# A change to a kernel

A Trainium2 kernel in raw Bass. Each change is traced through the code before it is run; then its result is given, and at the end why.

## The inputs

The reference program's inputs, by name, type and shape:

~~~text
L0_attn_hidden_states: float32 [1, 1024, 512]
L0_attn_wq: float32 [512, 6144]
L0_attn_wkv: float32 [512, 8256]
L0_attn_wo: float32 [4096, 512]
L0_ffn_W_gate: float32 [512, 8]
L0_ffn_b_gate: float32 [8]
L0_ffn_W_e: float32 [8, 512, 512]
L0_ffn_b_e: float32 [8, 512]
L1_attn_in_proj_w: float32 [10304, 512]
L1_attn_conv_weight: float32 [6144, 4]
L1_attn_conv_bias: float32 [6144]
L1_attn_dt_bias: float32 [64]
L1_attn_A_log: float32 [64]
L1_attn_D: float32 [64]
L1_attn_norm_weight: float32 [4096]
L1_attn_out_proj_w: float32 [512, 4096]
L1_ffn_W_up: float32 [512, 512]
L1_ffn_gate_w: float32 [4, 512]
L1_ffn_expert_bias: float32 [4]
L1_ffn_lora_A: float32 [4, 8, 512]
L1_ffn_lora_B: float32 [4, 512, 8]
~~~

## The kernel

This version passes the check below. Parts that the changes do not touch are left out, as marked.

~~~python
import concourse.bass as bass
from concourse import mybir
from contextlib import ExitStack
F32 = mybir.dt.float32
F32R = mybir.dt.float32r
BF16 = mybir.dt.bfloat16
ALU = mybir.AluOpType
ACT = mybir.ActivationFunctionType
AX = mybir.AxisListType
P = 128
D = 512
S = 1024
T = S // P
C = D // P
HALF = 512
EPS = 1e-5
def build(nc, stages, hidden, wq, wkv, wo, w_gate, b_gate, w_e, b_e, in_proj_w, conv_weight, conv_bias,
          dt_bias, a_log, d_skip, norm_weight, out_proj_w, w_up, gate_w, expert_bias, lora_a, lora_b, out):
    whole = ExitStack()
    with whole:
        def sb(stack, name, shape, dtype=F32):
            return stack.enter_context(nc.sbuf_tensor(name, shape, dtype))
        def sem(stack, name):
            return stack.enter_context(nc.semaphore(name))
# ... lines 25 to 27 left out
        ident = sb(whole, "ident", [P, P])
        zero_col = sb(whole, "zero_col", [P, 1])
        ps = whole.enter_context(nc.psum_tensor("ps", [P, 8, HALF], F32))
# ... lines 31 to 36 left out
        with ExitStack() as st:
            x_loaded = sem(st, "x_loaded")
            ident_zeroed = sem(st, "ident_zeroed")
            with nc.Block() as block:
                @block.sync
                def _(sp):
# ... lines 43 to 46 left out
                def _(pool):
                    pool.memset(zero_col[:, :], 0.0)
                    pool.memset(ident[:, :], 0.0).then_inc(ident_zeroed, 1)
# ... lines 50 to 52 left out
        def inverse_root(dve, step, n0, r, root, v, tmp):
            dve.reciprocal(r, root).then_inc(step, 1)
            dve.wait_ge(step, n0 + 1)
            dve.tensor_tensor(tmp, r, r, ALU.mult).then_inc(step, 1)
            dve.wait_ge(step, n0 + 2)
            dve.tensor_tensor(tmp, tmp, v, ALU.mult).then_inc(step, 1)
            dve.wait_ge(step, n0 + 3)
            dve.tensor_scalar(tmp, tmp, -0.5, 1.5, ALU.mult, ALU.add).then_inc(step, 1)
            dve.wait_ge(step, n0 + 4)
            dve.tensor_tensor(r, r, tmp, ALU.mult).then_inc(step, 1)
        def layer_norm(tag):
            with ExitStack() as st:
# ... lines 65 to 79 left out
                with nc.Block() as block:
                    @block.vector
                    def _(dve):
# ... lines 83 to 92 left out
                        for t in range(T):
                            dve.tensor_scalar(xn[:, t, :], x_res[:, t, :], mean_var[:, t, 0:1],
                                              rstd[:, t:t + 1], ALU.subtract, ALU.mult).then_inc(xn_ready, 1)
                        for t in range(T):
                            dve.wait_ge(hi_done, t + 1)
                            cols = slice(t * P, (t + 1) * P)
                            dve.tensor_tensor(xnT_lo[:, :, cols],
                                              ps[:, t % banks, :].rearrange("p (c n) -> p c n", c=C),
                                              xnT_hi[:, :, cols].bitcast(F32), ALU.subtract).then_inc(lo_done, 1)
                    @block.tensor
                    def _(pe):
                        for t in range(T):
# ... lines 105 to 107 left out
                            for c in range(C):
                                last = pe.transpose(ps[:, t % banks, c * P:(c + 1) * P],
                                                    xn[:, t, c * P:(c + 1) * P], ident[:, :])
                            last.then_inc(turned, 1)
                    @block.scalar
                    def _(act):
                        act.wait_ge(var_ready, 1)
                        act.activation(root[:, :], var[:, :], ACT.Sqrt).then_inc(root_ready, 1)
                        for t in range(T):
                            act.wait_ge(turned, t + 1)
                            act.activation(xnT_hi[:, :, t * P:(t + 1) * P],
                                           ps[:, t % banks, :].rearrange("p (c n) -> p c n", c=C),
                                           ACT.Copy).then_inc(hi_done, 1)
        def rank_mask(dve, step, n0, logits, mask, gt, eq, before, E, K, scale):
            shape = [P, T, E, E]
            rival = logits.rearrange("p (t j) -> p t j", j=E).unsqueeze(2).to_broadcast(shape)
            own = logits.rearrange("p (t e) -> p t e", e=E).unsqueeze(3).to_broadcast(shape)
            v = [a.rearrange("p (t e j) -> p t e j", e=E, j=E) for a in (gt, eq)]
            for k, ins in enumerate((
                lambda: dve.tensor_tensor(v[0], rival, own, ALU.is_gt),
                lambda: dve.tensor_tensor(v[1], rival, own, ALU.is_equal),
                lambda: dve.tensor_tensor(v[1], v[1], before.unsqueeze(1).to_broadcast(shape), ALU.mult),
                lambda: dve.tensor_tensor(v[0], v[0], v[1], ALU.add),
                lambda: dve.tensor_reduce(mask, v[0].rearrange("p t e j -> p (t e) j"), AX.X, ALU.add),
                lambda: dve.tensor_scalar(mask, mask, K - 0.5, scale, ALU.is_lt, ALU.mult),
# ... lines 133 to 136 left out
        def experts_ffn(tag):
            E, K, SCALE, RING = 8, 2, 0.25, 4
            with ExitStack() as st:
# ... lines 140 to 154 left out
                before = sb(st, f"before{tag}", [P, E, E])
# ... lines 156 to 173 left out
                with nc.Block() as block:
                    @block.sync
                    def _(sp):
# ... lines 177 to 186 left out
                    def _(pool):
                        pool.sem_inc(w_split, 2)
                        pool.memset(before[:, :, :], 1.0).then_inc(pool_step, 1)
# ... lines 190 to 192 left out
                        pool.affine_select(out=before[:, :, :], in_=before[:, :, :], compare_op=ALU.is_gt, fill=0.0,
# ... lines 194 to 198 left out
                        with pool.Fori(0, E // 2) as i:
                            for k in range(2):
                                pool.wait_ge(w_loaded[k], (i + 1) * 16)
                                pool.wait_ge(y_ready, i * 2 * T + (k + 1) * T)
                                pool.tensor_tensor(w_hi[k][:, :, :], w_raw[:, k, :, :],
                                                   zero_col[:, :].unsqueeze(2).to_broadcast([P, C, D]), ALU.add).then_inc(hi_step, 1)
                                pool.wait_ge(hi_step, i * 2 + (k + 1))
                                pool.tensor_tensor(w_lo[k][:, :, :], w_raw[:, k, :, :], w_hi[k][:, :, :].bitcast(F32),
                                                   ALU.subtract).then_inc(w_split, 1)
                    @block.tensor
                    def _(pe):
                        pe.sem_inc(y_ready, 2 * T)
                        pe.wait_ge(dve_step, 2)
                        for h in range(2):
                            for c in range(C):
                                rhs = xn_cols(c, h * HALF, (h + 1) * HALF)
# ... lines 215 to 217 left out
                        for t in range(T):
                            last = pe.transpose(ps[:, 2, t * E:(t + 1) * E], logitsT[:, t * P:(t + 1) * P],
                                                ident[0:E, 0:E])
# ... lines 221 to 223 left out
                        with pe.Fori(0, E // 2) as i:
                            for k in range(2):
                                pe.wait_ge(w_split, i * 2 + (k + 3))
                                for t in range(T):
                                    n = k * T + t
                                    bank = ps[:, 4 + n % RING, :]
                                    pe.wait_ge(relu_done, i * 2 * T + (n + 1))
                                    for c in range(C):
                                        mm3(pe, bank, xn_cols(c, t * P, (t + 1) * P),
                                            (w_hi[k][:, c, :], w_lo[k][:, c, :]), c == 0, False)
                                    pe.matmul(bank, ones_two[:, :],
# ... lines 235 to 237 left out
                    def _(act):
                        act.sem_inc(relu_done, RING)
                        act.wait_ge(logitsT_ready, 1)
                        act.activation(logitsT[:, :].rearrange("e (h n) -> e h n", h=2), ps[0:E, 0:2, :], ACT.Copy)\
                           .then_inc(logitsT_copied, 1)
                        act.wait_ge(mask_ready, 1)
                        with act.Fori(0, E // 2) as i:
                            for k in range(2):
                                for t in range(T):
# ... lines 247 to 249 left out
                                    act.activation(relu[:, n % 2, :], ps[:, 4 + n % RING, :], ACT.Relu,
# ... lines 251 to 253 left out
                    def _(dve):
                        dve.sem_inc(added, 2)
# ... lines 256 to 258 left out
                        dve.tensor_tensor(g_lo[:, :, :], g_raw[:, :, :], g_hi[:, :, :].bitcast(F32), ALU.subtract)\
# ... lines 260 to 263 left out
                        dve.scalar_tensor_tensor(b_two[:, :, :], b_hi[:, :, :].bitcast(F32), row_neg[:, 0:1],
                                                 b_raw[:, :, :], ALU.mult, ALU.add).then_inc(dve_step, 1)
                        dve.wait_ge(logits_turned, 1)
                        dve.tensor_tensor(logits[:, :].rearrange("p (t e) -> p t e", e=E),
                                          ps[:, 2, 0:T * E].rearrange("p (t e) -> p t e", e=E),
                                          g_bias[:, :].unsqueeze(1).to_broadcast([P, T, E]), ALU.add)\
                           .then_inc(dve_step, 1)
                        n = rank_mask(dve, dve_step, 5, logits[:, :], mask[:, :], gt[:, :], eq[:, :],
                                      before[:, :, :], E, K, SCALE)
                        dve.wait_ge(dve_step, n)
                        dve.sem_inc(mask_ready, 1)
                        with dve.Fori(0, E // 2) as i:
                            for k in range(2):
                                for t in range(T):
                                    n = k * T + t
                                    dve.wait_ge(relu_done, i * 2 * T + (n + 1 + RING))
                                    dve.tensor_tensor(x_res[:, t, :], x_res[:, t, :], relu[:, n % 2, :], ALU.add)\
                                       .then_inc(added, 1)
        def attention(tag):
            H, DN, DQ, HP = 32, 128, 192, 2
            TURNS = H // HP
            SCALE = DQ ** -0.5
            RING = 4
            with ExitStack() as st:
                raw = {k: sb(st, f"a_raw_{k}", [P, 2 * D]) for k in ("q", "k", "v", "o")}
                w = {k: [sb(st, f"a_w{part}_{k}", [P, 2 * D], F32R) for part in ("hi", "lo")] for k in ("q", "k", "v", "o")}
                cols4 = "p (c n) -> p c n"
                wq2, wk2, wv2 = [[a[:, :].rearrange(cols4, c=C) for a in w[k]] for k in ("q", "k", "v")]
                wo2 = [a[:, :].rearrange("p (h n) -> p h n", h=HP) for a in w["o"]]
                qT = [sb(st, f"qT_{part}", [P, HP, S], F32R) for part in ("hi", "lo")]
                kT = [sb(st, f"kT_{part}", [P, HP, S], F32R) for part in ("hi", "lo")]
                V = [sb(st, f"V_{part}", [P, T, HP * DN], F32R) for part in ("hi", "lo")]
                prob = sb(st, "prob", [P, 2, S])
                PT = [sb(st, f"PT_{part}", [P, T, HALF], F32R) for part in ("hi", "lo")]
# ... lines 298 to 305 stand in the diff
                raw_loaded = {k: sem(st, f"a_loaded_{k}") for k in "qkvo"}
                split_done = {k: sem(st, f"a_split_{k}") for k in "qkvo"}
                hi_step = sem(st, "a_hi_step")
                pool_step = sem(st, "a_pool_step")
                consts = sem(st, "a_consts")
                zeroed = sem(st, "a_pt_zeroed")
                bank_full = sem(st, "a_bank_full")
                hi_done = sem(st, "a_hi_done")
                bank_free = sem(st, "a_bank_free")
                scores_full = sem(st, "scores_full")
                shift_ready = sem(st, "shift_ready")
# ... lines 317 to 352 stand in the diff
                        return [(0, n)]
                    return [(0, HALF), (HALF, max(n, HALF + 256))]
                def split_views(step):
                    kind = step[0]
                    if kind == "qk":
                        _, hh, m, h = step
                        dst = qT if m == "q" else kT
                        return (lambda b: b[:, :]), [a[:, hh, h * HALF:(h + 1) * HALF] for a in dst]
# ... lines 361 to 373 stand in the diff
                        sp.wait_ge(consts, 1)
                        wq_v = wq.rearrange("(c p) (h e) -> p c h e", p=P, e=DQ)
                        wk_v = wkv[:, 0:H * DN].rearrange("(c p) (h e) -> p c h e", p=P, e=DN)
                        wv_v = wkv[:, H * DN:2 * H * DN].rearrange("(c p) (h e) -> p c h e", p=P, e=DN)
                        wo_v = wo.rearrange("(h p) n -> p h n", p=DN)
                        with sp.Fori(0, TURNS) as i:
                            for key, src in (("q", wq_v), ("k", wk_v), ("v", wv_v)):
                                sp.wait_ge(split_done[key], i + 1)
                                dst = raw[key][:, :].rearrange("p (c h e) -> p c h e", c=C, h=HP)
                                for c in range(C):
                                    sp.dma_start(dst[:, c], src[:, c, bass.ds(i * HP, HP), 0:DN]).then_inc(raw_loaded[key], 16)
                            sp.wait_ge(split_done["o"], i + 1)
                            sp.dma_start(raw["o"][:, :].rearrange("p (h n) -> p h n", h=HP),
                                         wo_v[:, bass.ds(i * HP, HP), :]).then_inc(raw_loaded["o"], 16)
                    @block.gpsimd
                    def _(pool):
                        for key in "qkvo":
                            pool.sem_inc(split_done[key], 1)
                        pool.memset(later_f[:, :], 0.0).then_inc(pool_step, 1)
                        pool.tensor_copy(ident_bf[:, :], ident[:, :]).then_inc(consts, 1)
# ... lines 394 to 398 left out
                        last_use = {"q": use_of(("qk", 1, "q", 1)), "k": use_of(("qk", 1, "k", 1)),
                                    "v": use_of(("v", 3)), "o": use_of(("wo", T - 1))}
                        with pool.Fori(0, TURNS) as i:
                            for n, key in enumerate("qkvo"):
                                pool.wait_ge(raw_loaded[key], (i + 1) * (16 if key == "o" else 16 * C))
                                pool.wait_ge(bank_full, i * USES + (last_use[key] + 1))
                                hi, lo = w[key]
                                pool.tensor_tensor(hi[:, :], raw[key][:, :], zero_col[:, :].to_broadcast([P, 2 * D]), ALU.add).then_inc(hi_step, 1)
                                pool.wait_ge(hi_step, i * 4 + (n + 1))
                                pool.tensor_tensor(lo[:, :], raw[key][:, :], hi[:, :].bitcast(F32), ALU.subtract)\
                                    .then_inc(split_done[key], 1)
                    @block.tensor
                    def _(pe):
                        pe.sem_inc(bank_full, USES)
                        pe.wait_ge(consts, 2)
                        with pe.Fori(0, TURNS) as i:
                            use = 0
                            for step in steps:
                                kind = step[0]
                                if kind in ring_kinds:
                                    pe.wait_ge(bank_free, i * USES + (use + 1))
                                    bank = ps[:, 4 + use % RING, :]
                                    use += 1
                                if kind == "qk":
                                    _, hh, m, h = step
                                    if hh == 0 and h == 0:
                                        pe.wait_ge(split_done[m], i + 2)
                                    wt = wq2 if m == "q" else wk2
                                    for c in range(C):
                                        last = mm3(pe, bank, [a[:, c, hh * DN:(hh + 1) * DN] for a in wt],
                                                   xn_cols(c, h * HALF, (h + 1) * HALF), c == 0, c == C - 1)
                                elif kind == "v":
                                    if step[1] == 0:
                                        pe.wait_ge(split_done["v"], i + 2)
                                    for k in range(2):
                                        t = 2 * step[1] + k
                                        for c in range(C):
                                            last = mm3(pe, bank[:, k * 256:(k + 1) * 256], xn_cols(c, t * P, (t + 1) * P),
                                                       [a[:, c, :] for a in wv2], c == 0, c == C - 1)
                                elif kind == "s":
                                    u = step[1]
                                    hh, qt = units[u]
                                    pe.wait_ge(exp_done, i * N_UNITS + (u + 1))
                                    if qt == 0:
                                        pe.wait_ge(bank_free, i * USES + (use_of(("qk", hh, "k", 1)) + 1 + RING))
                                    sbank = ps[:, 2 * (u % 2):2 * (u % 2) + 2, :].rearrange("p b n -> p (b n)")
                                    q0 = qt * P
                                    for a, b in pieces(qt):
                                        mm3(pe, sbank[:, a:b], [x[:, hh, q0:q0 + P] for x in qT],
                                            [x[:, hh, a:b] for x in kT], True, False)
                                    last = pe.matmul(sbank[:, q0:q0 + P], ident_bf[:, :], later[:, :],
                                                     start=False, stop=True, skip_group_check=True)
                                    last.then_inc(scores_full, 1)
# ... lines 452 to 461 stand in the diff
                                    pe.wait_ge(bank_free, i * USES + (use_of(tail_step) + 1 + RING))
                                    if (hh, c) == (0, 0):
                                        pe.wait_ge(zeroed, 2)
                                    for k in range(4 * c + 4):
                                        q0 = max(0, k - 4 * c) * P
                                        if k == T - 1:
                                            q0 = 256
                                        last = mm3(pe, bank[:, q0:HALF], [x[:, k, hh * DN:(hh + 1) * DN] for x in V],
                                                   [x[:, k, q0:HALF] for x in PT], k == 0, k == 4 * c + 3)
                                elif kind == "wo":
# ... lines 472 to 478 stand in the diff
                                if kind in ring_kinds:
                                    last.then_inc(bank_full, 1)
                    @block.scalar
                    def _(act):
                        act.sem_inc(exp_done, 2)
                        act.sem_inc(hi_done, SPLITS)
                        with act.Fori(0, TURNS) as i:
# ... lines 486 to 492 stand in the diff
                                    prev = [s for s in steps if s[0] == "t" and s[1] == (u - 2) % N_UNITS][-1]
                                    turn_back = 1 if u < 2 else 0
                                    act.wait_ge(bank_full, i * USES + (use_of(prev) + 1 + (1 - turn_back) * USES))
# ... lines 496 to 506 stand in the diff
                                        _, u, k0, k1 = step
                                        hh, qt = units[u]
                                        if qt % 4 == 0 and k0 == 0:
                                            before = (hh, 0) if qt == 4 else (hh - 1, 1)
                                            if before[0] < 0:
                                                act.wait_ge(bank_full, i * USES + (use_of(("pv", HP - 1, 1)) + 1))
                                            else:
                                                act.wait_ge(bank_full, i * USES + (use_of(("pv", *before)) + 1 + USES))
                                    src, dst = split_views(step)
                                    act.activation(dst[0], src(bank), ACT.Copy).then_inc(hi_done, 1)
# ... lines 517 to 523 stand in the diff
                            use = split = 0
                            for step in steps:
                                kind = step[0]
                                if kind == "s":
                                    u = step[1]
                                    n = (units[u][1] + 1) * P
                                    dve.wait_ge(scores_full, i * N_UNITS + (u + 1))
                                    sbank = ps[:, 2 * (u % 2):2 * (u % 2) + 2, :].rearrange("p b n -> p (b n)")
                                    dve.tensor_reduce(top[:, u % 2:u % 2 + 1], sbank[:, 0:n], AX.X, ALU.max)\
                                       .then_inc(top_found, 1)
# ... lines 534 to 547 stand in the diff
                                    if kind == "wo":
# ... lines 549 to 555 stand in the diff
                                        dve.tensor_tensor(dst[1], src(bank), dst[0].bitcast(F32), ALU.subtract)\
                                           .then_inc(bank_free, 1)
        def lora_ffn(tag):
            E, R, SCALE = 4, 8, 1.0
            ER = E * R
            GA = E + ER
            RING = 4
            with ExitStack() as st:
                up_nat = sb(st, f"up_nat{tag}", [P, C, D])
                ga_nat = sb(st, f"ga_nat{tag}", [GA, D])
                lb_nat = sb(st, f"lb_nat{tag}", [P, C, E, R])
                e_bias = sb(st, f"e_bias{tag}", [P, E])
# ... lines 568 to 575 left out
                before = sb(st, f"before{tag}", [P, E, E])
# ... lines 577 to 590 left out
                SPLITS = [u for u in uses if u[0] in ("ga", "lb", "up", "z")]
                bank_of = {u: ps[:, n % RING, :] for u, n in at.items()}
                def split_of(u):
                    b = bank_of[u]
                    kind, k = u
                    if kind == "ga":
                        return b[:, 0:C * GA].rearrange("p (c n) -> p c n", c=C), [a[:, :, :] for a in gaT]
                    if kind == "lb":
                        return b[0:ER, :], [a[:, :] for a in lbT]
                    if kind == "up":
                        return b, [a[:, k, :] for a in upT]
                    return b[0:ER, :], [a[:, k * HALF:(k + 1) * HALF] for a in zT]
                with nc.Block() as block:
                    @block.sync
                    def _(sp):
# ... lines 606 to 613 left out
                    def _(pool):
                        pool.memset(before[:, :, :], 1.0).then_inc(pool_step, 1)
                        pool.wait_ge(pool_step, 1)
                        pool.affine_select(out=before[:, :, :], in_=before[:, :, :], compare_op=ALU.is_gt, fill=0.0,
# ... lines 618 to 620 left out
                    def _(pe):
                        pe.wait_ge(loaded, 16 * 8)
                        for n, u in enumerate(uses):
                            kind, k = u
                            b = bank_of[u]
                            if n >= RING:
                                pe.wait_ge(free, n - RING + 1)
                            if kind == "ga":
                                for c in range(C):
                                    last = pe.transpose(b[:, c * GA:(c + 1) * GA], ga_nat[:, c * P:(c + 1) * P],
                                                        ident[0:GA, 0:GA])
                            elif kind == "lb":
                                for c in range(C):
                                    last = pe.transpose(b[0:ER, c * P:(c + 1) * P],
                                                        lb_nat[:, c, :, :].rearrange("p e r -> p (e r)"), ident[:, :])
                            elif kind == "up":
                                for o in range(C):
                                    last = pe.transpose(b[:, o * P:(o + 1) * P], up_nat[:, o, k * P:(k + 1) * P],
                                                        ident[:, :])
                            elif kind == "lzT":
                                pe.wait_ge(free, at[("ga", 0)] + 1)
                                for c in range(C):
                                    last = mm3(pe, b[0:GA, :], [a[:, c, :] for a in gaT],
                                               xn_cols(c, k * HALF, (k + 1) * HALF), c == 0, c == C - 1)
                            elif kind == "lz":
                                pe.wait_ge(free, at[("lzT", 1)] + 1)
                                for t in range(T):
                                    last = pe.transpose(b[:, t * GA:(t + 1) * GA], lzT[:, t * P:(t + 1) * P],
                                                        ident[0:GA, 0:GA])
                            elif kind == "z":
                                pe.wait_ge(z_ready, 1)
                                for t in range(4):
                                    last = pe.transpose(b[0:ER, t * P:(t + 1) * P], z[:, 4 * k + t, :], ident[:, :])
# ... lines 654 to 662 left out
                    def _(act):
                        for u in SPLITS:
                            act.wait_ge(full, at[u] + 1)
                            src, dst = split_of(u)
                            act.activation(dst[0], src, ACT.Copy).then_inc(hi_done, 1)
                    @block.vector
                    def _(dve):
                        for n, u in enumerate(uses):
                            kind, k = u
                            b = bank_of[u]
                            if u in SPLITS:
                                dve.wait_ge(hi_done, SPLITS.index(u) + 1)
                                src, dst = split_of(u)
                                dve.tensor_tensor(dst[1], src, dst[0].bitcast(F32), ALU.subtract).then_inc(free, 1)
                            elif kind == "lzT":
                                dve.wait_ge(full, n + 1)
                                dve.tensor_copy(lzT[:, k * HALF:(k + 1) * HALF], b[0:GA, :]).then_inc(free, 1)
                            elif kind == "lz":
# ... lines 681 to 685 left out
                                dve.tensor_tensor(logits[:, :].rearrange("p (t e) -> p t e", e=E), lz[:, :, 0:E],
                                                  e_bias[:, :].unsqueeze(1).to_broadcast([P, T, E]), ALU.add)\
                                   .then_inc(dve_step, 1)
                                dve.wait_ge(pool_step, 2)
                                m = rank_mask(dve, dve_step, 1, logits[:, :], mask[:, :], gt[:, :], eq[:, :],
                                              before[:, :, :], E, 1, SCALE)
                                dve.wait_ge(dve_step, m)
                                dve.tensor_tensor(z[:, :, :].rearrange("p t (e r) -> p t e r", r=R),
                                                  lz[:, :, E:GA].rearrange("p t (e r) -> p t e r", r=R),
                                                  mask[:, :].rearrange("p (t e) -> p t e", e=E).unsqueeze(3)
                                                  .to_broadcast([P, T, E, R]), ALU.mult).then_inc(z_ready, 1)
                            elif kind == "y":
                                dve.wait_ge(full, n + 1)
                                dve.scalar_tensor_tensor(x_res[:, k, :], b, 0.5, x_res[:, k, :], ALU.mult, ALU.add)\
                                   .then_inc(free, 1)
        class Tally:
            def __init__(self, semaphore, per_turn, unit=1):
                self.sem, self.per, self.unit = semaphore, per_turn, unit
            def start(self, eng):
                eng.sem_inc(self.sem, self.per * self.unit)
# ... lines 706 to 710 left out
        def mamba(tag):
            H, PD, N, G, K = 64, 64, 128, 8, 4
# ... lines 713 to 717 left out
            with ExitStack() as st:
# ... lines 719 to 724 left out
                after = sb(st, "after", [P, P])
# ... lines 726 to 730 left out
                with ExitStack() as pre:
# ... lines 732 to 746 left out
                    with nc.Block() as block:
                        @block.sync
                        def _(sp):
# ... lines 750 to 761 left out
                        def _(pool):
# ... lines 763 to 771 left out
                        def _(pe):
                            pe.wait_ge(loaded, 16 * 8)
                            for c in range(C):
                                last = pe.transpose(ps[:, 0, c * H:(c + 1) * H], wdt_nat[:, c * P:(c + 1) * P],
                                                    ident[0:H, 0:H])
                            last.then_inc(pe_step, 1)
                            pe.wait_ge(dve_step, 1)
                            for h in range(2):
                                for c in range(C):
                                    last = mm3(pe, ps[0:H, 1 + h, :], [x[:, c, :] for x in wdtT],
                                               xn_cols(c, h * HALF, (h + 1) * HALF), c == 0, c == C - 1)
# ... lines 783 to 794 left out
                        def _(act):
# ... lines 796 to 810 left out
                        def _(dve):
                            dve.wait_ge(act_step, 1)
                            dve.tensor_tensor(wdtT[1][:, :, :], ps[:, 0, 0:C * H].rearrange("p (c n) -> p c n", c=C),
                                              wdtT[0][:, :, :].bitcast(F32), ALU.subtract).then_inc(dve_step, 1)
# ... lines 815 to 842 left out
                NATS, NB, RING = 14, 4, 4
# ... lines 844 to 855 left out
                E = sb(st, "decay", [P, 2, HG, P])
# ... lines 857 to 865 left out
                steps = [("nat", 0)]
# ... lines 867 to 912 left out
                scaled = Tally(sem(st, "m_scaled"), 2)
# ... lines 914 to 932 left out
                with nc.Block() as block:
                    @block.sync
                    def _(sp):
# ... lines 936 to 950 left out
                    def _(pe):
                        for x in tallies["pe"]:
                            x.start(pe)
                        with pe.Fori(0, G) as i:
                            for s in steps:
# ... lines 956 to 980 left out
                                elif kind == "g":
                                    cols = slice(k * P, (k + 1) * P)
# ... lines 983 to 993 left out
                                elif kind == "y":
# ... lines 995 to 998 left out
                                    for j in range(4):
                                        cols = b[:, j * P:(j + 1) * P]
# ... lines 1001 to 1021 left out
                    def _(act):
                        for x in tallies["act"]:
                            x.start(act)
                        with act.Fori(0, G) as i:
                            for s in steps:
# ... lines 1027 to 1041 left out
                                elif kind == "proj":
                                    j, h = k - 4, s[2]
                                    ct = i * 4 + j if j < 4 else i + (I // P + (j - 4) * G)
                                    cols = slice(h * HALF, (h + 1) * HALF)
# ... lines 1046 to 1069 left out
                                elif kind == "ss":
# ... lines 1071 to 1080 left out
                                    scaled.wait(act, i, k)
# ... lines 1082 to 1084 left out
                    def _(pool):
# ... lines 1086 to 1112 left out
                    def _(dve):
# ... lines 1114 to 1182 left out
        steps = [("f0a", experts_ffn), ("at0", attention), ("f0b", experts_ffn),
# ... lines 1184 to 1187 left out
        with ExitStack() as st:
            stored = sem(st, "out_stored")
            with nc.Block() as block:
                @block.sync
                def _(sp):
# ... lines 1193 to 1199 left out
def kernel(**inputs):
# ... lines 1201 to 1206 left out
    for name in _INS:
        a = _np.ascontiguousarray(inputs[name])
        arrays[f"in_{name}_dram"] = a
        args.append(nc.dram_tensor(f"in_{name}_dram", a.shape, _mybir.dt.from_np(a.dtype), kind="ExternalInput").ap())
# ... lines 1211 to 1214 left out
~~~

## The check

Each version is built for the chip and then run in the instruction-level simulator with its race detector on. The run must end, and the outputs must be finite and agree with the reference within bounds. A version can fail by a data race, a semaphore race, a deadlock, NaN or inf, wrong values, a read of memory that it has not written, or a refusal by the build. The simulator fills memory that was never written with NaN and refuses most reads of bytes that still belong to an earlier tile.

## Change 1, to the kernel above

~~~diff
--- before.py
+++ after.py
@@ -298,8 +298,10 @@
                 oT = [sb(st, f"oT_{part}", [P, HP, S], F32R) for part in ("hi", "lo")]
                 top = sb(st, "row_top", [P, 2])
                 shift = sb(st, "row_shift", [P, 2])
-                total = sb(st, "row_total", [P, 2])
-                share = sb(st, "row_share", [P, 2])
+                total = sb(st, "row_total", [P, 4])
+                share = sb(st, "row_share", [P, 4])
+                share_row = sb(st, "share_row", [P, HALF])
+                o_norm = sb(st, "o_norm", [P, HALF])
                 ident_bf = sb(st, "ident_bf", [P, P], BF16)
                 later_f = sb(st, "later_f", [P, P])
                 later = sb(st, "later_keys", [P, P], BF16)
@@ -317,36 +319,37 @@
                 top_found = sem(st, "top_found")
                 exp_done = sem(st, "exp_done")
                 share_found = sem(st, "share_found")
-                scaled = sem(st, "prob_scaled")
-                steps = [("qk", 0, m, h) for m in "qk" for h in range(2)]
-                steps += [("s", 0), ("v", 0), ("n", 0)]
-                steps += [("qk", 1, m, h) for m in "qk" for h in range(2)] + [("v", k) for k in range(1, 4)]
+                o_scaled = sem(st, "o_scaled")
+                o_hi_done = sem(st, "o_hi_done")
+                o_lo_done = sem(st, "o_lo_done")
                 units = [(hh, qt) for hh in range(HP) for qt in range(T)]
                 N_UNITS = len(units)
-                pending = None
+                head0 = [("qk", 0, m, h) for m in "qk" for h in range(2)]
+                head1 = [("qk", 1, m, h) for m in "qk" for h in range(2)]
+                beside = {0: [("v", 1)], 1: [("v", 2)], 2: [("v", 3)], 3: [], 4: head1[0:1], 5: head1[1:3], 6: head1[3:]}
+                steps = head0 + [("v", 0), ("s", 0), ("e", 0), ("s", 1), ("e", 1)]
+                pending = []
                 for u, (hh, qt) in enumerate(units):
-                    if u + 1 < N_UNITS:
-                        steps.append(("s", u + 1))
+                    steps += beside.get(u, [])
+                    if u + 2 < N_UNITS:
+                        steps.append(("s", u + 2))
                     for k0 in range(0, qt + 1, 4):
                         steps.append(("t", u, k0, min(k0 + 4, qt + 1)))
-                    if u + 1 < N_UNITS:
-                        steps.append(("n", u + 1))
-                    if pending:
-                        steps.append(pending)
-                        pending = None
+                    if u + 2 < N_UNITS:
+                        steps.append(("e", u + 2))
+                    steps += pending
+                    pending = []
                     if qt % 4 == 3:
-                        pending = ("pv", hh, qt // 4)
-                steps.append(pending)
-                steps += [("wo", t) for t in range(T)]
-                ring_kinds = ("qk", "v", "t", "pv", "wo")
+                        pending = [("sh", hh, qt // 4), ("pv", hh, qt // 4), ("ol", hh, qt // 4)]
+                steps += [("wo", t) for t in range(4)] + pending + [("wo", t) for t in range(4, T)]
+                ring_kinds = ("qk", "v", "t", "sh", "pv", "wo")
                 USES = sum(s[0] in ring_kinds for s in steps)
-                SPLITS = sum(s[0] in ("qk", "v", "t", "pv") for s in steps)
+                SPLITS = sum(s[0] in ("qk", "v", "t") for s in steps)
                 assert USES % RING == 0
                 def use_of(step):
                     return [s for s in steps if s[0] in ring_kinds].index(step)
                 def split_of(step):
-                    return [s for s in steps if s[0] in ring_kinds and s[0] != "wo"].index(step)
-                last_pv = {(hh, c): split_of(("pv", hh, c)) for hh in range(HP) for c in range(2)}
+                    return [s for s in steps if s[0] in ("qk", "v", "t")].index(step)
                 def pieces(qt):
                     n = max((qt + 1) * P, 256)
                     if n <= HALF:
@@ -361,13 +364,10 @@
                     if kind == "v":
                         k = step[1]
                         return (lambda b: b[:, :].rearrange("p (t n) -> p t n", t=2)), [a[:, 2 * k:2 * k + 2, :] for a in V]
-                    if kind == "t":
-                        _, u, k0, k1 = step
-                        q0 = (units[u][1] % 4) * P
-                        return (lambda b: b[:, 0:(k1 - k0) * P].rearrange("p (k n) -> p k n", n=P)), \
-                            [a[:, k0:k1, q0:q0 + P] for a in PT]
-                    _, hh, c = step
-                    return (lambda b: b[:, :]), [a[:, hh, c * HALF:(c + 1) * HALF] for a in oT]
+                    _, u, k0, k1 = step
+                    q0 = (units[u][1] % 4) * P
+                    return (lambda b: b[:, 0:(k1 - k0) * P].rearrange("p (k n) -> p k n", n=P)), \
+                        [a[:, k0:k1, q0:q0 + P] for a in PT]
                 with nc.Block() as block:
                     @block.sync
                     def _(sp):
@@ -452,10 +452,16 @@
                                 elif kind == "t":
                                     _, u, k0, k1 = step
                                     if k0 == 0:
-                                        pe.wait_ge(scaled, i * N_UNITS + (u + 1 + 2))
+                                        pe.wait_ge(exp_done, i * N_UNITS + (u + 1 + 2))
                                     for k in range(k0, k1):
                                         last = pe.transpose(bank[:, (k - k0) * P:(k - k0 + 1) * P],
                                                             prob[:, u % 2, k * P:(k + 1) * P], ident[:, :])
+                                elif kind == "sh":
+                                    _, hh, c = step
+                                    pe.wait_ge(share_found, i * N_UNITS + (8 * hh + 4 * c + 4))
+                                    for m in range(4):
+                                        last = pe.transpose(bank[:, m * P:(m + 1) * P],
+                                                            share[:, m:m + 1].to_broadcast([P, P]), ident[:, :])
                                 elif kind == "pv":
                                     _, hh, c = step
                                     tail_step = [s for s in steps if s[0] == "t" and units[s[1]] == (hh, 4 * c + 3)][-1]
@@ -472,7 +478,8 @@
                                     t = step[1]
                                     if t == 0:
                                         pe.wait_ge(split_done["o"], i + 2)
-                                        pe.wait_ge(bank_free, i * USES + (use_of(("pv", HP - 1, 1)) + 1 + RING))
+                                    if t % 4 == 0:
+                                        pe.wait_ge(o_lo_done, i * 4 + (3 + t // 4))
                                     for hh in range(HP):
                                         last = mm3(pe, bank, [x[:, hh, t * P:(t + 1) * P] for x in oT],
                                                    [x[:, hh, :] for x in wo2], hh == 0, hh == HP - 1)
@@ -486,7 +493,7 @@
                             use = 0
                             for step in steps:
                                 kind = step[0]
-                                if kind == "s":
+                                if kind == "e":
                                     u = step[1]
                                     n = (units[u][1] + 1) * P
                                     act.wait_ge(shift_ready, i * N_UNITS + (u + 1))
@@ -496,11 +503,18 @@
                                     sbank = ps[:, 2 * (u % 2):2 * (u % 2) + 2, :].rearrange("p b n -> p (b n)")
                                     act.activation(prob[:, u % 2, 0:n], sbank[:, 0:n], ACT.Exp,
                                                    bias=shift[:, u % 2:u % 2 + 1], scale=SCALE,
-                                                   accum_out=total[:, u % 2:u % 2 + 1]).then_inc(exp_done, 1)
+                                                   accum_out=total[:, u % 4:u % 4 + 1]).then_inc(exp_done, 1)
                                 elif kind in ring_kinds:
                                     bank = ps[:, 4 + use % RING, :]
                                     use += 1
-                                    if kind == "wo":
+                                    if kind == "pv":
+                                        _, hh, c = step
+                                        act.wait_ge(o_scaled, i * 4 + (2 * hh + c + 1))
+                                        if (hh, c) in ((0, 0), (0, 1)):
+                                            act.wait_ge(bank_full, i * USES + (use_of(("wo", 4 * c + 3)) + 1))
+                                        act.activation(oT[0][:, hh, c * HALF:(c + 1) * HALF], o_norm[:, :], ACT.Copy)\
+                                           .then_inc(o_hi_done, 1)
+                                    if kind not in ("qk", "v", "t"):
                                         continue
                                     act.wait_ge(bank_full, i * USES + (use + USES))
                                     if kind == "t":
@@ -517,7 +531,6 @@
                     @block.vector
                     def _(dve):
                         dve.sem_inc(bank_free, RING)
-                        dve.sem_inc(scaled, 2)
                         for part in PT:
                             dve.memset(part[:, T - 1, 256:384].bitcast(F32), 0.0).then_inc(zeroed, 1)
                         with dve.Fori(0, TURNS) as i:
@@ -534,14 +547,12 @@
                                     dve.wait_ge(top_found, i * N_UNITS + (u + 1))
                                     dve.tensor_scalar(shift[:, u % 2:u % 2 + 1], top[:, u % 2:u % 2 + 1], -SCALE, None,
                                                       ALU.mult).then_inc(shift_ready, 1)
-                                elif kind == "n":
-                                    u = step[1]
-                                    n = (units[u][1] + 1) * P
-                                    dve.wait_ge(exp_done, i * N_UNITS + (u + 1 + 2))
-                                    dve.reciprocal(share[:, u % 2:u % 2 + 1], total[:, u % 2:u % 2 + 1]).then_inc(share_found, 1)
-                                    dve.wait_ge(share_found, i * N_UNITS + (u + 1))
-                                    dve.tensor_scalar(prob[:, u % 2, 0:n], prob[:, u % 2, 0:n], share[:, u % 2:u % 2 + 1],
-                                                      None, ALU.mult).then_inc(scaled, 1)
+                                elif kind == "ol":
+                                    _, hh, c = step
+                                    dve.wait_ge(o_hi_done, i * 4 + (2 * hh + c + 1))
+                                    cols = slice(c * HALF, (c + 1) * HALF)
+                                    dve.tensor_tensor(oT[1][:, hh, cols], o_norm[:, :], oT[0][:, hh, cols].bitcast(F32),
+                                                      ALU.subtract).then_inc(o_lo_done, 1)
                                 elif kind in ring_kinds:
                                     bank = ps[:, 4 + use % RING, :]
                                     use += 1
@@ -549,7 +560,24 @@
                                         t = step[1]
                                         dve.wait_ge(bank_full, i * USES + (use + USES))
                                         dve.tensor_tensor(x_res[:, t, :], x_res[:, t, :], bank, ALU.add).then_inc(bank_free, 1)
+                                    elif kind == "sh":
+                                        dve.wait_ge(bank_full, i * USES + (use + USES))
+                                        dve.tensor_copy(share_row[:, :], bank).then_inc(bank_free, 1)
+                                    elif kind == "pv":
+                                        _, hh, c = step
+                                        dve.wait_ge(bank_full, i * USES + (use + USES))
+                                        dve.wait_ge(bank_free, i * USES + (use_of(("sh", hh, c)) + 1 + RING))
+                                        dve.tensor_tensor(o_norm[:, :], bank, share_row[:, :], ALU.mult).then_inc(bank_free, 1)
                                     else:
+                                        if kind == "t" and step[2] == 0:
+                                            _, u, k0, k1 = step
+                                            dve.wait_ge(exp_done, i * N_UNITS + (u + 1 + 2))
+                                            if units[u][1] % 4 == 0:
+                                                before = [x for x in steps if x[0] == "sh" and 8 * x[1] + 4 * x[2] < u]
+                                                dve.wait_ge(bank_full, i * USES + (use_of(before[-1]) + 1 + USES) if before
+                                                            else i * USES + (use_of(("sh", HP - 1, 1)) + 1))
+                                            dve.reciprocal(share[:, units[u][1] % 4:units[u][1] % 4 + 1],
+                                                           total[:, u % 4:u % 4 + 1]).then_inc(share_found, 1)
                                         split += 1
                                         dve.wait_ge(hi_done, i * SPLITS + (split + SPLITS))
                                         src, dst = split_views(step)
~~~

### Trace

1. The diff, hunk by hunk.
 - Buffers: `total` and `share` grow to four columns; `share_row` and `o_norm`, each [P, HALF] fp32, are new.
 - Semaphores and schedule: `scaled` goes; `o_scaled`, `o_hi_done`, `o_lo_done` arrive. Steps gain "e", "sh" and "ol"; "n" goes. USES and SPLITS are redefined.
 - `split_views`: the "pv" view goes.
 - PE: "t" waits on `exp_done`; "sh" transposes a broadcast of `share`; "wo" waits on `o_lo_done`.
 - Scalar: exp moves to "e" and accumulates into `total[:, u % 4]`; "pv" gains a copy `o_norm` -> `oT[0]`.
 - Vector: the start of `scaled` and the "n" body go; "ol" writes `oT[1]`; "sh" copies to `share_row`; "pv" writes `o_norm`; "t" gains the reciprocal.

2. Counts. Ring uses are 8 "qk", 4 "v", 24 "t" (per head four single and four double), 4 "sh", 4 "pv", 8 "wo", so USES = 52, divisible by RING = 4. SPLITS = 8 + 4 + 24 = 36. Scalar starts `hi_done` at 36 and increments only for qk, v and t; vector increments its `split` only in the else branch. First wait is 0 + (1 + 36) = 37 and the last of the turn 72, so these agree.

3. New operands. `share[:, m:m + 1].to_broadcast([P, P])` is an fp32 SBUF operand into an fp32 PSUM transpose with fp32 `ident`. Each of four outputs covers 128 columns, 512 in all, one 2 KiB bank. out[j, q] = share[q], matching "pv" output whose columns are queries. The multiply has one PSUM input and one SBUF input, within the one-PSUM-input rule of the Trainium skill's PSUM page. The growth is about 4 KiB per partition and the total cannot be formed.

4. Score banks and `prob`. Does the two-ahead schedule overwrite scores? `s(0)` and `s(1)` wait for `exp_done` 1 and 2, met by the initial 2. `s(2)` waits for 3, the completion of exp 0, which last reads banks 0 and 1. `e(2)` rewrites `prob[:, 0]`; scalar first waits on `bank_full` for the last transpose of unit 0. Both reuses are covered.

5. Columns of `total`. Exp 4 rewrites column 0, last read by reciprocal 0. Step `s(4)` stands in iteration 2, after `t(0)` on the vector queue. There vector waits for `hi_done`, subtracts, then later waits `scores_full` and `top_found` before signalling `shift_ready` 5. The Trainium skill states strict FIFO for this engine. The reciprocal precedes that whole chain, and exp 4 follows its end.

6. Does the wait before reciprocal 4 hang? Steps at u = 4 are `qk(1,q,0)`, `s(6)`, `t(4,0,4)`, `t(4,4,5)`, `e(6)`, `sh(0,0)`, `pv(0,0)`, `ol(0,0)`. Vector at `t(4,0,4)` has `before = [sh(0,0), ...]` filtered by 0 < 4, thus waits for `bank_full` through `sh(0,0)`. Counting uses: 4 qk, v0 is use 4; v1, t0 are 5, 6; v2, t1 are 7, 8; v3, t2 are 9, 10; t3 is 11; qk is 12; t4 is 13 and 14; sh is 15; pv is 16.
 PE at use 15 needs `bank_free` 16, meaning 12 releases after the initial 4, uses 0 to 11. Vector has made those before it reaches t4; it has also released use 12. `share_found` is 4 after units 0 to 3. PE can issue sh, so vector's wait is satisfied and column 0 is read before it is rewritten.

7. Scalar at `t(4,0,4)` waits for `pv(0,0)` before rewriting PT. PE at use 16 needs `bank_free` 17, 13 releases, through use 12, already made. It also needs the tail t3, use 11: 11 + 1 + 4 = 16, made. So `pv(0,0)` runs and `bank_full` reaches 52 + 17 = 69. Scalar then copies the t4 pieces, vector subtracts them, and scalar performs `e(6)`. No cycle exists up to here.

8. Next, `pv(0,0)`. On scalar:
 `act.wait_ge(o_scaled, i * 4 + (2 * hh + c + 1))`, with i = 0, hh = 0, c = 0, needs `o_scaled` >= 1. Who increments it?
 - The multiply producing `o_norm` is `dve.tensor_tensor(o_norm[:, :], bank, share_row[:, :], ALU.mult).then_inc(bank_free, 1)`: it raises `bank_free` only.
 - "sh" raises `bank_free`, the reciprocal `share_found`, "ol" `o_lo_done`, and the scalar copy `o_hi_done`.
 - Starts printed are `bank_full` on PE, `exp_done` and `hi_done` on scalar, `bank_free` on vector. There is no start for `o_scaled`.
 - `o_scaled` is named in the declaration and in this wait alone. The pool lines 394 to 398 are left out, but the diff leaves them as they were, when the name did not exist.
 So its value stays at 0 and scalar stops here.

9. Consequence. Vector multiplies for `pv(0,0)` after 52 + 17 on `bank_full` and the sh release 15 + 1 + 4 = 20, then enters "ol" and waits for `o_hi_done` >= 1. Its only increment is scalar's copy behind the blocked wait. Vector stops too.
 PE goes on with the u = 5 work until it needs ring releases that vector never makes, or an exponential that scalar never computes. The block cannot end, on every schedule.

10. Remaining places, briefly. "wo" for t = 0 waits for `o_lo_done` 3, and with it stuck at 0 no weight product begins. The first pv also carries a wait for `wo(3)` of the previous turn: in turn 0 its threshold is use + 1 with no added 52, below the start value, hence immediate. A second write of `o_norm` against the earlier "ol" read is never reached. `share_row` is written before its only read, with the explicit `bank_free` wait between.

11. Weighing. Schedule, ring and column reuse close up to the first "pv". The forecast is a hang in turn 0 at scalar's wait on `o_scaled`, a semaphore with no increment. It is certain, and no race or unwritten read was found before it in the printed lines.

Verdict before the run: it deadlocks (chance of passing: 2 in 100).

### Result

The version deadlocked.

~~~text
DeadlockException: Deadlock detected!
simulate(): machine quiescent with 31 timeline(s) still parked — deadlock:
  core 0 I-1230: parked on SemWait { wait: SyncWait { sync_type: semaphore, id: 143, ant_name: Some("a_bank_full"), wait_mode: sem_ge_reg, wait_value: None, wait_reg: Some("Pool_tmp_1227") }, receive_overhead_ns: 35 }
  core 0 I-1636: parked on SemWait { wait: SyncWait { sync_type: semaphore, id: 145, ant_name: Some("a_bank_free"), wait_mode: sem_ge_reg, wait_value: None, wait_reg: Some("PE_tmp_1633") }, receive_overhead_ns: 29 }
  core 0 I-2133: parked on SemWait { wait: SyncWait { sync_type: semaphore, id: 151, ant_name: Some("o_scaled"), wait_mode: sem_ge_reg, wait_value: None, wait_reg: Some("Activation_tmp_2129") }, receive_overhead_ns: 4 }
  core 0 I-2436: parked on SemWait { wait: Sync
~~~

## Trying a fix

Steps 8 and 9 found it: I-2133, Activation, is parked on `o_scaled`, id 143 and 145 being `a_bank_full` and `a_bank_free`; the message is cut at I-2436. The repair needs a signal tied to the multiply, and `bank_free` already carries one per "pv".

~~~diff
--- before.py
+++ after.py
@@ -320,5 +320,4 @@
                 exp_done = sem(st, "exp_done")
                 share_found = sem(st, "share_found")
-                o_scaled = sem(st, "o_scaled")
                 o_hi_done = sem(st, "o_hi_done")
                 o_lo_done = sem(st, "o_lo_done")
@@ -510,5 +509,5 @@
                                     if kind == "pv":
                                         _, hh, c = step
-                                        act.wait_ge(o_scaled, i * 4 + (2 * hh + c + 1))
+                                        act.wait_ge(bank_free, i * USES + (use_of(("pv", hh, c)) + 1 + RING))
                                         if (hh, c) in ((0, 0), (0, 1)):
                                             act.wait_ge(bank_full, i * USES + (use_of(("wo", 4 * c + 3)) + 1))
~~~

For `pv(0,0)` the wait becomes 16 + 1 + 4 = 21, reached when the multiply finishes. Every `bank_free` increment comes from vector in use order, so later ones follow the counted ones. Vector then waits in "ol" only for the scalar copy, so no cycle forms. The remaining risk lies in code never run so far: the broadcast transpose, the reuse of `oT` and the turn boundary. Their counts close on paper. Chance of passing: 88 in 100.

The patched version passed the check.

The run confirms that the version ends with sound values; it was not run on a chip. The patch cures the fault: `bank_free` 21 comes with the multiply's completion, with no added order and nothing given up. The forecast's "code never run so far: the broadcast transpose" is false: scalar reached the `o_scaled` wait after `pv(0,0)`, which PE issues after `sh(0,0)`. Dropping the declaration only tidies, and no run tested it alone.

## Why change 1 failed

The deciding rule comes from the code: a wait for 1 on a semaphore left at 0 never passes. Before the change, scalar's "pv" copy read the bank after `bank_full`, which PE raises, and the multiply of `prob` raised `scaled` itself. A chip would hang too; the Trainium skill's page on debugging hangs lists unsatisfiable semaphore waits as a cause.

The trace in hindsight. The forecast before the first run was right, and step 8 decided it.

One false statement stands in step 8: "Starts printed are `bank_full` on PE, `exp_done` and `hi_done` on scalar, `bank_free` on vector". Pool's `pool.sem_inc(split_done[key], 1)` is a printed start too. It does not touch `o_scaled`.

The counts recompute: 52 uses, 36 splits, `bank_full` 69 and `bank_free` 20 at the first "pv". The omitted Pool lines 394 to 398 hold no increment of `o_scaled`, as the parked wait confirms. The run of the patched version found no fault in the ring and column reuse closed in steps 4 to 7, or in the `o_norm` reuse of step 10.

To carry over. When a change adds a semaphore, find its increment as well as its wait, above all where the instruction that produces the data already carries `.then_inc` on another semaphore.
